# A change to a kernel

A Trainium2 kernel in raw Bass. Each change is traced through the code before it is run; then its result is given, and at the end why.

## The inputs

From the reference program:

~~~python
kernel_name = 'mk_flamingo_gated_d2_seqx_r8_4b876e'
~~~

The reference program's inputs, by name, type and shape:

~~~text
x: float32 [16, 128, 128]
ctx_1024: float32 [16, 77, 128]
g_xattn: float32 [2]
g_ffn: float32 [2]
L0_xattn_W: float32 [128, 128]
L0_xattn_b: float32 [128]
L0_ffn_input_ids: int32 [2, 64]
L0_ffn_gate_w: float32 [16, 128]
L0_ffn_gate_b: float32 [16]
L0_ffn_w13: float32 [16, 128, 128]
L0_ffn_w2: float32 [16, 128, 64]
L0_ffn_w13_s: float32 [128, 128]
L0_ffn_w2_s: float32 [128, 64]
L1_xattn_Wq: float32 [128, 128]
L1_xattn_bq: float32 [128]
L1_xattn_Wk: float32 [128, 128]
L1_xattn_bk: float32 [128]
L1_xattn_Wv: float32 [128, 128]
L1_xattn_bv: float32 [128]
L1_xattn_Wo: float32 [128, 128]
L1_xattn_bo: float32 [128]
L1_ffn_router_w: float32 [8, 128]
L1_ffn_up_proj: float32 [8, 128, 256]
L1_ffn_down_proj: float32 [8, 128, 128]
~~~

## The kernel

This version passes the check below. Parts that the changes do not touch are left out, as marked.

~~~python
from contextlib import ExitStack
import concourse.bass as bass
from concourse import mybir
F32 = mybir.dt.float32
F32R = mybir.dt.float32r
ALU = mybir.AluOpType
ACT = mybir.ActivationFunctionType
AX = mybir.AxisListType.X
P = 128
NB = 16
S = 77
GB = 4
NG = NB // GB
GT = GB * P
GS = GB * S
NH, HD = 16, 8
HG = 4
NHG = NH // HG
HK = NH * S
NU = 2
UH = NH // NU
UK = UH * S
UD = UH * HD
CU = -(-UK // P)
NC = NU * CU
VW = 3 * HD
EPS = 1e-5
START = 1
LOW = -1e30
GONE = -3e30
SUB_EXP = (0, 3)
BIAS_EXP = (1, 2)
QSCALE = float(HD) ** -0.5
def chunk_rows(c):
    return min(P, UK - c % CU * P)
def chunk_col(c):
    return c // CU * UK + c % CU * P
def chunk_head(c):
    return c % CU * P // S
def value_pieces():
    out = []
    for h in range(NH):
        k = 0
        while k < S:
            at = h % UH * S + k
            n = min(S - k, P - at % P)
            out.append((h, h // UH * CU + at // P, at % P, k, n))
            k += n
    return out
class Moe:
    def __init__(self, name, phase, experts, topk, units, shared, scale, x_base, lo_base, route_base):
        self.name, self.phase, self.E, self.K = name, phase, experts, topk
        self.units, self.shared, self.scale = units, shared, scale
        self.W = experts + 8 - topk
        self.x_base, self.lo_base, self.route_base = x_base, lo_base, route_base
def flamingo(nc, x, ctx, g_xattn, g_ffn, w0, b0, gate_w, gate_b, w13, w2, w13_s, w2_s,
             wq, bq, wk, bk, wv, bv, wo, bo, router_w, up, down, ident, vs_seed, out):
    with ExitStack() as stack:
        at = [16512]
        def sb(name, shape, dt=F32, offset=None):
            size = 4
            for n in shape[1:]:
                size *= n
            if offset is None:
                offset = at[0]
                at[0] += -(-size // 32) * 32
            place[name] = offset
            return nc.alloc_sbuf_tensor_at(name, shape, dt, offset=offset)
        place = {}
        def psum(name, shape=(P, 512)):
            return stack.enter_context(nc.psum_tensor(name, list(shape), F32))
        def sem(name):
            return stack.enter_context(nc.semaphore(name))
        X = sb("X", [P, NB * P])
        xh = sb("xh", [P, 2 * GT], F32R)
        xl = sb("xl", [P, 2 * GT], F32R)
        xf = sb("xf", [P, GT], F32, place["xl"])
        KS = sb("KS", [P, NB * HK], F32R)
        wraw = sb("wraw", [P, 4, P], F32, place["KS"])
        w13raw = sb("w13raw", [P, 17 * P], F32, place["KS"] + 16 * P)
        w2raw = sb("w2raw", [P, NB * 64 + 128], F32, place["KS"] + 16 * P + 4 * 17 * P)
        VS = sb("VS", [P, NB, NC * VW])
        WBH = sb("WBH", [P, 17 * P], F32R)
        WBL = sb("WBL", [P, 17 * P], F32R)
        UPH = sb("UPH", [P, 8 * 2 * P], F32R, place["WBH"])
        UPL = sb("UPL", [P, 8 * 2 * P], F32R, place["WBL"])
        W2T = sb("W2T", [P, 9, P])
        sg = sb("sg", [P, 2, GT])
        hb = sb("hb", [P, 2, GT])
        hs = sb("hs", [64, GT])
        PX = sb("PX", [P, 2, HK], F32, place["sg"])
        kr = sb("kr", [P, NHG, NB * S])
        QS = sb("QS", [P, NHG * GT], F32R, place["kr"])
        VX = sb("VX", [P, 2 * NC * P + 320], F32, place["kr"] + 4 * NHG * GT)
        CN = sb("CN", [P, NB, P])
        upraw = sb("upraw", [P, 8 * 2 * P], F32, place["CN"])
        cT = sb("cT", [P, NB * S])
        downw = sb("downw", [P, 8, P], F32, place["cT"])
        MT = sb("MT", [P, NB * S + 48])
        pt = sb("pt", [P, NC * P], F32, place["MT"])
        Vn = sb("Vn", [P, NB, P])
        bctx = sb("bctx", [1, NB * S])
        ct = sb("ct", [P, GT], F32R, place["bctx"])
        selB = sb("selB", [P, 16, 64], F32R, place["Vn"])
        selD = sb("selD", [16, 8], F32R)
        RK = sb("RK", [P, NHG, 6, 32], F32R)
        RQ = sb("RQ", [P, NHG, 5, 32], F32R, None)
        I = sb("I", [P, P])
        xn = sb("xn", [P, GT])
        WX = sb("WX", [P, 3, P])
        WQH = sb("WQH", [P, P], F32R)
        WQL = sb("WQL", [P, P], F32R)
        W0 = sb("W0", [P, P])
        graw = sb("graw", [24, P])
        GWH = sb("GWH", [P, 24], F32R)
        GWL = sb("GWL", [P, 24], F32R)
        kf = sb("kf", [P, GS], F32, place["sg"])
        kh = sb("kh", [P, GS], F32R, place["sg"] + 1 * 1280)
        kl = sb("kl", [P, GS], F32R, place["sg"] + 2 * 1280)
        PA = sb("PA", [P, GS], F32, place["sg"] + 3 * 1280)
        ptA = sb("ptA", [S, GT], F32, place["sg"] + 4 * 1280)
        qf = sb("qf", [P, GT], F32, place["W2T"])
        qh = sb("qh", [P, GT], F32R, place["W2T"] + 4 * GT)
        qf0 = sb("qf0", [P, GT], F32, place["MT"])
        qh0 = sb("qh0", [P, GT], F32R, place["MT"] + 4 * GT)
        sumT = sb("sumT", [P, P], F32, place["Vn"])
        recT = sb("recT", [P, P], F32, place["Vn"] + 4 * P)
        OTs = sb("OTs", [P, P], F32, place["Vn"] + 8 * P)
        bvr = sb("bvr", [P, P])
        tgbo = sb("tgbo", [P, P])
# ... lines 131 to 142 left out
        cmx = sb("cmx", [P, NHG, HG])
        lgT = sb("lgT", [16, GT], F32, place["bctx"] + 4 * GT)
        ql = sb("ql", [P, GT], F32R, place["lgT"])
        lgt = sb("lgt", [P, GB, 16])
        score = sb("score", [P, GB, 16])
        valsB = sb("valsB", [P, GB, 20])
        valsD = sb("valsD", [P, GB, 14])
        repB = sb("repB", [P, GB, 20])
        repD = sb("repD", [P, GB, 14])
        top = sb("top", [P, GB, 8])
        keepB = sb("keepB", [P, GB, 8])
        keepD = sb("keepD", [P, GB, 8])
        rsm = sb("rsm", [P, 2, GB])
        comb = sb("comb", [P, GB, 16])
        CH = sb("CH", [P, GB, 32], F32R)
        assert at[0] <= 229344, at[0]
        bank = [psum(f"bank{i}") for i in range(5)]
        Ybank = psum("Ybank", (P, 2 * 512))
        Tb = psum("Tb")
        bC = [Ybank[:, 0:GT], Ybank[:, GT:2 * GT], bank[4], Tb]
        bOut = [bank[3], Ybank[:, GT:2 * GT]]
        bR0 = [Ybank[:, 0:GT], Tb[:]]
        bVn = [Ybank[:, 0:GT], Ybank[:, GT:2 * GT], bank[3], bank[4]]
        Gb, Ub, Cb = bank[0:2], bank[2:4], bank[4]
        in_id, in_ctx, in_x0, in_x, in_small, in_w, in_w0, in_b0, in_gw, in_col = map(sem, (
            "in_id", "in_ctx", "in_x0", "in_x", "in_small", "in_w", "in_w0", "in_b0", "in_gw", "in_col"))
        gw_hi, sel_rdy = sem("gw_hi"), sem("sel_rdy")
        in_w13, in_w2, in_up, in_seed, in_vs = map(sem, ("in_w13", "in_w2", "in_up", "in_seed", "in_vs"))
        built = sem("built")
        d_set = sem("d_set")
        tg_rdy = sem("tg_rdy")
        su_mm, su_a, su_d = map(sem, ("su_mm", "su_a", "su_d"))
        stats, aggr, var_rdy, rstd_rdy, xn_rdy, xnT, xh_rdy, xl_rdy, x_done = map(sem, (
            "stats", "aggr", "var_rdy", "rstd_rdy", "xn_rdy", "xnT", "xh_rdy", "xl_rdy", "x_done"))
        a_sc, a_max, a_exp, a_ptr, a_ptc, a_sum, a_rec, a_r, a_pv = map(sem, (
            "a_sc", "a_max", "a_exp", "a_ptr", "a_ptc", "a_sum", "a_rec", "a_r", "a_pv"))
        v_mm, v_done, k_mm, k_f, k_h, k_l, rk_mm, kr_done, ks_done = map(sem, (
            "v_mm", "v_done", "k_mm", "k_f", "k_h", "k_l", "rk_mm", "kr_done", "ks_done"))
        route = {n: sem("route_" + n) for n in (
            "mm", "act", "lgT", "exp", "mx", "sub", "score", "vals", "top", "keep", "rep", "msk", "w", "sum", "rec",
            "comb", "hi", "lo", "tr", "rdy")}
        q_mm, q_f, q_h, q_l, qs_mm, qs_done, bo_add = map(sem, (
            "q_mm", "q_f", "q_h", "q_l", "qs_mm", "qs_done", "bo_add"))
        c_sc, c_mx, c_sub, c_exp, c_tr, c_ev, c_pv, c_sum, c_rs, c_norm, c_wo, c_fin = map(sem, (
            "c_sc", "c_mx", "c_sub", "c_exp", "c_tr", "c_ev", "c_pv", "c_sum", "c_rs", "c_norm", "c_wo", "c_fin"))
        vs_zero, vx_rdy, wo_rdy = sem("vs_zero"), sem("vx_rdy"), sem("wo_rdy")
        sh_up, sh_silu, sh_hid = map(sem, ("sh_up", "sh_silu", "sh_hid"))
        up_split, centred = sem("up_split"), sem("centred")
        stored = sem("stored")
        mB = Moe("B", 1, 16, 4, 8, 1, 2.5, 4, 0, 0)
        mD = Moe("D", 3, 8, 2, 8, 0, 1.0, 8, 8, 4)
        for m in (mB, mD):
            m.g_done, m.u_done = sem(m.name + "_gate"), sem(m.name + "_up")
            m.c_done, m.dn = sem(m.name + "_spread"), sem(m.name + "_down")
            m.s_done, m.t2 = sem(m.name + "_silu"), sem(m.name + "_gated")
            m.h_done = sem(m.name + "_hidden")
        mB.wh, mB.wl, mB.wd, mB.sel, mB.vals, mB.rep, mB.keep = WBH, WBL, W2T, selB, valsB, repB, keepB
        mD.wh, mD.wl, mD.wd, mD.sel, mD.vals, mD.rep, mD.keep = UPH, UPL, downw, selD, valsD, repD, keepD
        mB.gcol, mB.ucol = (lambda k: k * P), (lambda k: (8 + k) * P)
        mD.gcol, mD.ucol = (lambda k: 2 * k * P), (lambda k: (2 * k + 1) * P)
        mB.gw, mD.gw = 0, 16
        mB.crow, mD.crow = 96, 0
        mB.spread = lambda k: selB[96:P, 2 * k:2 * k + 2, :].rearrange("p e i -> p (e i)")
        mD.spread = lambda k: selD[:, k:k + 1].to_broadcast([16, P])
        mB.tg, mD.tg = 2, 3
        passed = {e: sem(f"passed_{n}") for e, n in (
            (nc.vector, "dve"), (nc.tensor, "pe"), (nc.gpsimd, "pool"))}
        def wait_apart(eng, semaphore, value):
            eng.wait_ge(semaphore, value)
            eng.sem_inc(passed[eng], 1)
        def slot(g):
            return (g % 2) * GT
        def used(g, k):
            return not (isinstance(g, int) and g == 0 and k < 2)
        pieces = value_pieces()
        block = stack.enter_context(nc.Block())
        @block.sync
        def _(sp):
            def load_x(g, signal):
                sp.dma_start(X[:, g * GT:(g + 1) * GT].rearrange("p (b d) -> p b d", b=GB),
                             x[g * GB:(g + 1) * GB].rearrange("b t d -> t b d")).then_inc(signal, 16)
# ... lines 224 to 244 left out
            sp.wait_ge(v_done, NG)
            for h, c, row, key, n in pieces:
                col = c * VW + (h % UH - chunk_head(c)) * HD
                sp.dma_start(VS[row:row + n, :, col:col + HD],
                             Vn[key:key + n, :, h * HD:(h + 1) * HD]).then_inc(in_vs, 16)
            sp.wait_ge(a_pv, START + NG)
            sp.wait_ge(rk_mm, START + NG * NHG)
# ... lines 252 to 256 left out
                sp.dma_start(VX[:, n * NC * P:(n + 1) * NC * P], vs_seed).then_inc(in_seed, 16)
            for g in range(NG):
                sp.wait_ge(x_done, START + mD.x_base + g + 1)
                sp.dma_start(out[g * GB:(g + 1) * GB].rearrange("b t d -> t b d"),
                             X[:, g * GT:(g + 1) * GT].rearrange("p (b d) -> p b d", b=GB)).then_inc(stored, 16)
            sp.wait_ge(stored, 16 * NG)
        @block.gpsimd
        def _(pool):
            nc.gpsimd.memset(mhalf[:], -0.5)
            nc.gpsimd.memset(valsB[:], LOW)
            nc.gpsimd.memset(valsD[:], LOW)
            nc.gpsimd.memset(keepB[:], LOW)
            nc.gpsimd.memset(keepD[:], LOW)
            nc.gpsimd.memset(RK[:].bitcast(F32), 0.0)
            nc.gpsimd.memset(RQ[:].bitcast(F32), 0.0)
            nc.gpsimd.memset(ones[:], 1.0).then_inc(built, 1)
            pool.dma_start(graw[0:16, :], gate_w).then_inc(in_gw, 16)
            pool.dma_start(graw[16:24, :], router_w).then_inc(in_gw, 16)
            pool.dma_start(cols[:, 0:1], b0.unsqueeze(1)).then_inc(in_b0, 16)
            for dst, src in ((tg[:, 0:2], g_xattn), (tg[:, 2:4], g_ffn)):
                pool.dma_start(dst, src.partition_broadcast(P)).then_inc(in_small, 16)
            def inv_std(n):
                pool.wait_ge(var_rdy, n)
                nc.gpsimd.tensor_tensor(rstd[:], ve[:], mhalf[:], ALU.pow).then_inc(rstd_rdy, 1)
            def spread_keys(g, split_terms):
                for s in split_terms:
                    keys = kr[:, s, bass.ds(g * GS, GS)].rearrange("p (b k) -> p b k", b=GB)
                    dst = KS[:, bass.ds(g * (GB * HK), GB * HK)].rearrange(
                        "p (b s h k) -> p b s h k", b=GB, s=NHG, h=HG)[:, :, s]
                    for h in range(HG):
                        nc.gpsimd.tensor_tensor(dst[:, :, h], keys,
                                                mask4[:, h:h + 1].unsqueeze(2).to_broadcast([P, GB, S]),
                                                ALU.mult).then_inc(ks_done, 1)
            pool.wait_ge(built, 1)
            inv_std(1)
            for dst, src in ((bvr[:], bv), (tgbo[:], bo), (gbr[:], gate_b)):
                pool.dma_start(dst, src.partition_broadcast(P)).then_inc(in_small, 16)
            nc.gpsimd.memset(VS[:], 0.0).then_inc(vs_zero, 1)
            with pool.Fori(1, NG - 1) as g:
                inv_std(g + 1)
# ... lines 297 to 313 left out
            def split_up(n):
                part = bass.ds(n * 512, 512)
                nc.gpsimd.tensor_copy(UPH[:, part], upraw[:, part]).then_inc(up_split, 1)
                wait_apart(pool, up_split, 2 * n + 1)
                nc.gpsimd.tensor_tensor(UPL[:, part], upraw[:, part], UPH[:, part].bitcast(F32),
                                        ALU.subtract).then_inc(up_split, 1)
            def add_bo(g):
                wait_apart(pool, xn_rdy, 2 * NG + g + 1)
                xg = X[:, bass.ds(g * GT, GT)].rearrange("p (b d) -> p b d", b=GB)
                nc.gpsimd.tensor_tensor(xg, xg, tgbo[:].unsqueeze(1).to_broadcast([P, GB, P]),
                                        ALU.add).then_inc(bo_add, 1)
            def norm_apply(n, g):
                wait_apart(pool, xnT, n - 1)
                rows = [xn[:].rearrange("p (b d) -> p b d", b=GB),
                        X[:, bass.ds(g * GT, GT)].rearrange("p (b d) -> p b d", b=GB)]
                nc.gpsimd.tensor_tensor(rows[0], rows[1], mv[:, :, 0:1].to_broadcast([P, GB, P]),
                                        ALU.subtract).then_inc(centred, 1)
                wait_apart(pool, centred, n - 2 * NG - 1)
                nc.gpsimd.tensor_tensor(rows[0], rows[0], rstd[:].unsqueeze(2).to_broadcast([P, GB, P]),
                                        ALU.mult).then_inc(xn_rdy, 1)
# ... lines 334 to 348 left out
            def c_body(g, last):
                for t in range(GB):
                    if not (last and t == GB - 1):
                        place_values(GB * g + t + 1, (t + 1) % 2)
                    if t == 0:
                        add_bo(g)
                    if t == 1:
                        split_up(g)
                    if t == GB - 1 and not last:
                        inv_std(2 * NG + 3 + g)
                        norm_apply(2 * NG + 3 + g, (g + 2) % NG)
            pool.wait_ge(in_seed, 32)
            pool.wait_ge(in_vs, 16 * len(pieces))
            place_values(0, 0, first=True)
            inv_std(2 * NG + 2)
            norm_apply(2 * NG + 2, 1)
            pool.wait_ge(mB.dn, START + NG * mB.units)
            pool.wait_ge(in_up, 32)
            with pool.Fori(0, NG - 1) as g:
# ... lines 368 to 372 left out
        def _(pe):
# ... lines 374 to 390 left out
            for g in range(NG):
                pe.wait_ge(su_a, g + 1)
                mm(bank[g][:, 0:GS], W0[:], cT[:, g * GS:(g + 1) * GS], start=True, stop=True).then_inc(su_mm, 1)
            pe.wait_ge(in_b0, 16)
            for g in range(NG):
# ... lines 396 to 411 left out
            def norm_T(n):
                pe.wait_ge(xn_rdy, n)
                for t in range(GB):
                    i = tr(Tb[:, t * P:(t + 1) * P], xn[:, t * P:(t + 1) * P], I[:])
                i.then_inc(xnT, 1)
# ... lines 417 to 434 left out
            def a_scores(g):
                pe.wait_ge(xh_rdy, g + 1)
                mm(Ybank[:, bass.ds(slot(g), GS)], ones[0:1, :], bctx[0:1, bass.ds(g * GS, GS)], start=True, stop=False,
                   skip_group_check=True)
                for t in range(GB):
                    i = mm(Ybank[:, bass.ds(slot(g) + t * S, S)], xf[:, t * P:(t + 1) * P],
                           MT[:, bass.ds(g * GS + t * S, S)], start=False, stop=t == GB - 1, skip_group_check=True)
                i.then_inc(a_sc, 1)
            def a_keys(g):
                mm(bK[:, 0:GS], WX[:, 0, :], cT[:, bass.ds(g * GS, GS)], start=True, stop=True).then_inc(k_mm, 1)
            def a_repeat(g, terms):
                if terms[0] == 0:
                    pe.wait_ge(k_l, g + 1)
                for s in terms:
                    pe.wait_ge(kr_done, START + NHG * g + max(0, s - 1))
                    mm(bV[s % 2][:, 0:GS], RK[:, s, 2:6, :].rearrange("p a b -> p (a b)"), kh[:], start=True, stop=False)
                    mm(bV[s % 2][:, 0:GS], RK[:, s, 0:4, :].rearrange("p a b -> p (a b)"), kl[:],
                       start=False, stop=True).then_inc(rk_mm, 1)
            def a_probs_T(g):
                pe.wait_ge(a_exp, g + 1)
                pe.wait_ge(a_ptc, START + g)
                for t in range(GB):
                    i = tr(bT[0:S, t * P:(t + 1) * P], PA[:, t * S:(t + 1) * S], I[:])
                i.then_inc(a_ptr, 1)
            def a_mix(g):
                pe.wait_ge(a_ptc, START + g + 1)
                pe.wait_ge(x_done, START + g)
                for t in range(GB):
                    i = mm(bO[:, t * P:(t + 1) * P], ptA[:, t * P:(t + 1) * P],
                           CN[0:S, bass.ds(g * GB + t, 1), :].rearrange("p a d -> p (a d)"), start=True, stop=True)
                i.then_inc(a_pv, 1)
# ... lines 466 to 472 left out
            def a_body(g, scores, norm):
                if scores:
                    a_scores(g + 1)
                a_mix(g)
                if norm:
                    norm_T(g + 3)
                a_repeat(g, (0, 1))
                a_probs_T(g + 1)
                a_keys(g + 1)
                a_repeat(g, (2, 3))
            def split3(dst, w, col, xs, inc):
                for n, (wp, xp) in enumerate(((w[0], xh), (w[0], xl), (w[1], xh))):
                    i = mm(dst, wp[:, col:col + P], xp[:, bass.ds(xs, GT)], start=n == 0, stop=n == 2)
                i.then_inc(inc, 1)
            def m_gate(m, g, k):
                split3(Gb[k % 2][:], (m.wh, m.wl), m.gcol(k), slot(g), m.g_done)
            def m_linear(m, g, k):
                split3(Ub[k % 2][:], (m.wh, m.wl), m.ucol(k), slot(g), m.u_done)
            def m_up(m, g, k, ring=True):
                if ring:
                    pe.wait_ge(m.t2, m.units * g + k - 1)
                if k == 0:
                    pe.wait_ge(xl_rdy, m.lo_base + g + 1)
                m_gate(m, g, k)
                m_linear(m, g, k)
            def m_spread(m, g, k):
                pe.wait_ge(m.h_done, START + m.units * g + k)
                if k == 0:
                    pe.wait_ge(route["rdy"], m.route_base + g + 1)
                mm(Cb[:], m.spread(k), ct[m.crow:m.crow + 2 * m.E, :], start=True, stop=True).then_inc(m.c_done, 1)
            def m_down(m, g, k):
                if k == m.units:
                    wait_apart(pe, sh_hid, g + 1)
                else:
                    wait_apart(pe, m.h_done, START + m.units * g + k + 1)
                if k == 0:
                    pe.wait_ge(x_done, START + m.x_base + g - 1)
                rows = slice(0, 64) if k == m.units else slice(0, P)
                for t in range(GB):
                    lhs = hs[rows, t * P:(t + 1) * P] if k == m.units else hb[:, k % 2, t * P:(t + 1) * P]
                    i = mm(Ybank[:, bass.ds(slot(g) + t * P, P)], lhs, m.wd[rows, k, :],
                           start=(k == 0 and t == 0), stop=k == m.units - 1, skip_group_check=True)
                if k < m.units:
                    i.then_inc(m.dn, 1)
            def m_logits(m, g):
                pe.wait_ge(xl_rdy, m.lo_base + g + 1)
                for n, (wp, xp) in enumerate(((GWH, xh), (GWH, xl), (GWL, xh))):
                    i = mm(Tb[0:m.E, :], wp[:, m.gw:m.gw + m.E], xp[:, bass.ds(slot(g), GT)], start=n == 0, stop=n == 2)
                i.then_inc(route["mm"], 1)
            def m_logits_T(m, g):
                wait_apart(pe, route["act"], m.route_base + g + 1)
                for t in range(GB):
                    i = tr(Tb[:, t * m.E:(t + 1) * m.E], lgT[0:m.E, t * P:(t + 1) * P], I[0:m.E, 0:m.E])
                i.then_inc(route["lgT"], 1)
            def m_route_T(m, g):
                pe.wait_ge(route["lo"], m.route_base + g + 1)
                for t in range(GB):
                    i = tr(Tb[0:2 * m.E, t * P:(t + 1) * P], CH[:, t, 0:2 * m.E].bitcast(F32), I[:])
                i.then_inc(route["tr"], 1)
            def m_body(m, g, nxt, then=None):
                more = nxt is not None and nxt[1] is m
                m_spread(m, g, 0)
                route_next = nxt is not None and nxt[1] is not None
                for k in range(m.units):
                    if k == m.units - 1 and route_next:
                        m_route_T(nxt[1], nxt[2])
                    if k + 2 < m.units:
                        m_up(m, g, k + 2)
                    elif more:
                        m_up(m, g + 1, k + 2 - m.units)
                    if k == 0 and m.shared:
                        split3(Tb[:], (m.wh, m.wl), 2 * m.units * P, slot(g), sh_up)
                    if k + 1 < m.units:
                        m_spread(m, g, k + 1)
                    if k == 4 and route_next:
                        m_logits_T(nxt[1], nxt[2])
                    m_down(m, g, k)
                    if k == 1 and m.shared:
                        m_down(m, g, m.units)
                    if k == 1 and nxt is not None:
                        norm_T(nxt[0])
                    if k == 3 and route_next:
                        m_logits(nxt[1], nxt[2])
                    if then:
                        then(k)
            a_probs_T(0)
            a_keys(0)
            with pe.Fori(0, NG - 2) as g:
                a_body(g, True, True)
            pe.wait_ge(sel_rdy, 1)
            a_body(NG - 2, True, True)
            m_logits(mB, 0)
            a_mix(NG - 1)
            m_logits_T(mB, 0)
            a_repeat(NG - 1, range(NHG))
            m = mB
            pe.wait_ge(kr_done, START + NG * NHG)
            m_up(m, 0, 0, ring=False)
            m_route_T(m, 0)
            m_up(m, 0, 1, ring=False)
            pe.wait_ge(x_done, START + NG)
            m_body(m, 0, (NG + 2, m, 1))
            with pe.Fori(1, NG - 1) as g:
                m_body(m, g, (NG + g + 2, m, g + 1))
            bS3 = [bank[0], bank[1], bank[2], bank[0]]
            bP = [bank[4], Ybank[:, 0:GT], bank[4]]
            def c_query(g):
                pe.wait_ge(xl_rdy, NG + g + 1)
                for n, (wp, xp) in enumerate(((WQH, xh), (WQH, xl), (WQL, xh))):
                    i = mm(Tb[:], wp[:], xp[:, bass.ds(slot(g), GT)], start=n == 0, stop=n == 2)
                i.then_inc(q_mm, 1)
            def c_repeat(g, s):
                if s == 0:
                    pe.wait_ge(q_l, g + 1)
                pe.wait_ge(qs_done, NHG * g + s)
                mm(Tb[:], RQ[:, s, 1:5, :].rearrange("p a b -> p (a b)"), qh[:], start=True, stop=False)
                mm(Tb[:], RQ[:, s, 0:4, :].rearrange("p a b -> p (a b)"), ql[:],
                   start=False, stop=True).then_inc(qs_mm, 1)
            def c_repeat_first(s):
                if s == 0:
                    pe.wait_ge(q_l, 1)
                if s >= 2:
                    pe.wait_ge(qs_done, s - 1)
                mm(bR0[s % 2], RQ[:, s, 1:5, :].rearrange("p a b -> p (a b)"), qh0[:], start=True, stop=False)
                mm(bR0[s % 2], RQ[:, s, 0:4, :].rearrange("p a b -> p (a b)"), ql[:],
                   start=False, stop=True).then_inc(qs_mm, 1)
            def c_scores(g, t, s, first=False):
# ... lines 600 to 602 left out
                if s == 0:
                    pe.wait_ge(c_sub, len(SUB_EXP) * n)
                if s == 1 and not (t == 0 and first):
                    pe.wait_ge(c_exp, NHG * n - 1)
                if s == 3:
                    pe.wait_ge(c_sub, len(SUB_EXP) * n + 1)
                q = QS[:, s * GT + t * P:s * GT + (t + 1) * P]
                mm(bS3[s][:, 0:HG * S], q, KS[:, bass.ds(n * HK + s * HG * S, HG * S)],
                   start=True, stop=True).then_inc(c_sc, 1)
            need = [2, 4, 4]
            def c_transpose(g, t, r):
                n = GB * g + t
                pe.wait_ge(c_exp, NHG * n + need[r])
                pe.wait_ge(c_ev, START + 3 * n + (1 if r == 2 else 0))
                for c in range(4 * r, min(NC, 4 * r + 4)):
                    w = chunk_rows(c)
                    i = tr(bP[r][0:w, c % 4 * P:c % 4 * P + P], PX[:, t % 2, chunk_col(c):chunk_col(c) + w], I[:])
                i.then_inc(c_tr, 1)
# ... lines 621 to 636 left out
            def c_project(g, t):
                n = GB * g + t
                pe.wait_ge(c_norm, START + n + 1)
                mm(bOut[t % 2][:, 2 * P:3 * P], OTs[:], WX[:, 2, :], start=True, stop=True).then_inc(c_wo, 1)
            def c_body(g, first, last):
                for t in range(GB):
# ... lines 643 to 683 left out
            def c_ahead(k):
# ... lines 685 to 692 left out
                if k == mB.units - 1:
                    pe.wait_ge(ks_done, NG * NHG * HG)
                    pe.wait_ge(mB.h_done, START + mB.units * (NG - 1) + mB.units)
                    for s in range(3):
                        c_scores(0, 0, s, first=True)
# ... lines 698 to 714 left out
        def _(act):
            A = nc.scalar.activation
# ... lines 717 to 745 left out
            def norm_hi(n, dst):
                act.wait_ge(xnT, n)
                A(dst, Tb[:], ACT.Copy).then_inc(xh_rdy, 1)
            norm_hi(2, xf[:])
            def a_exps(g):
                act.wait_ge(a_max, g + 1)
                act.wait_ge(a_ptr, START + g)
                for t in range(GB):
                    i = A(PA[:, t * S:(t + 1) * S], Ybank[:, bass.ds(slot(g) + t * S, S)], ACT.Exp,
                          bias=amax[:, t:t + 1])
                i.then_inc(a_exp, 1)
            def a_probs(g):
                act.wait_ge(a_ptr, START + g + 1)
                act.wait_ge(a_pv, START + g)
                A(ptA[:], bank[1][0:S, :], ACT.Copy).then_inc(a_ptc, 1)
            def a_body(g, nxt, more):
                act.wait_ge(k_mm, g + 1)
                A(kf[:], bank[2][:, 0:GS], ACT.Identity, bias=cols[:, 2:3]).then_inc(k_f, 1)
                act.wait_ge(k_f, g + 1)
                act.wait_ge(rk_mm, START + NHG * g)
                A(kh[:], kf[:], ACT.Copy).then_inc(k_h, 1)
                if more:
                    a_exps(g + 1)
                else:
                    m_route_act(mB, 0)
                for s in range(NHG):
                    act.wait_ge(rk_mm, START + NHG * g + s + 1)
                    A(kr[:, s, bass.ds(g * GS, GS)], bank[3 * (s % 2)][:, 0:GS], ACT.Copy).then_inc(kr_done, 1)
                    if s == 0 and nxt is not None:
                        norm_hi(g + 3, nxt)
                    if s == 1 and more:
                        a_probs(g + 1)
            def m_silu(m, g, k):
                act.wait_ge(m.g_done, m.units * g + k + 1)
                if used(g, k):
                    act.wait_ge(m.h_done, START + m.units * g + k - 1)
                A(sg[:, k % 2, :], Gb[k % 2][:], ACT.Silu).then_inc(m.s_done, 1)
            def m_route_act(m, g):
                act.wait_ge(route["mm"], m.route_base + g + 1)
                if m is mB:
                    A(lgT[0:m.E, :], Tb[0:m.E, :], ACT.Tanh, scale=0.5).then_inc(route["act"], 1)
                else:
                    A(lgT[0:m.E, :], Tb[0:m.E, :], ACT.Copy).then_inc(route["act"], 1)
            def m_route_exp(m, g):
                if m is mD:
                    act.wait_ge(route["sub"], g + 1)
                    A(score[:, :, 0:8], lgt[:, :, 0:8], ACT.Exp).then_inc(route["exp"], 1)
            def m_route_copy(m, g):
                act.wait_ge(route["tr"], m.route_base + g + 1)
                A(ct[m.crow:m.crow + 2 * m.E, :], Tb[0:2 * m.E, :], ACT.Copy).then_inc(route["rdy"], 1)
            def m_body(m, g, nxt, then=None, begun=0):
                for k in range(m.units):
                    if k >= begun:
                        m_silu(m, g, k)
                    if then:
                        then(k)
                    if nxt is not None and k == 2:
                        norm_hi(nxt[0], xh[:, bass.ds(slot(nxt[2]), GT)])
                    if nxt is not None and nxt[1] is not None and k == 4:
                        m_route_act(nxt[1], nxt[2])
                    if nxt is not None and nxt[1] is not None and k == 5:
                        m_route_exp(nxt[1], nxt[2])
                    if nxt is not None and nxt[1] is not None and k == m.units - 1:
                        m_route_copy(nxt[1], nxt[2])
                    if k == 1 and m.shared:
                        act.wait_ge(sh_up, g + 1)
                        if used(g, 0):
                            act.wait_ge(m.dn, START + m.units * (g - 1) + 3)
                        A(hs[:], Tb[64:P, :], ACT.Silu).then_inc(sh_silu, 1)
# ... lines 815 to 827 left out
            def c_query(g, to=qf):
                act.wait_ge(q_mm, g + 1)
                if to is qf:
                    act.wait_ge(q_l, g)
                A(to[:], Tb[:], ACT.Identity, bias=cols[:, 1:2], scale=QSCALE).then_inc(q_f, 1)
            def c_repeat(g, s, src=Tb):
                act.wait_ge(qs_mm, NHG * g + s + 1)
                A(QS[:, s * GT:(s + 1) * GT], src[:], ACT.Copy).then_inc(qs_done, 1)
            bSa = [bank[0], bank[1], bank[2], bank[0]]
            def c_exps(g, t, s, first=False):
# ... lines 838 to 846 left out
                else:
                    act.wait_ge(c_sub, len(SUB_EXP) * n + SUB_EXP.index(s) + 1)
                    i = A(p, p, ACT.Exp)
                i.then_inc(c_exp, 1)
            bPa = [bank[4], Ybank[:, 0:GT], bank[4]]
            def c_copy(g, t, r):
                n = GB * g + t
                act.wait_ge(c_tr, START + 3 * n + r + 1)
                act.wait_ge(c_pv, START + n)
                w = min(NC, 4 * r + 4) * P - 4 * r * P
                A(pt[:, 4 * r * P:4 * r * P + w], bPa[r][:, 0:w], ACT.Copy).then_inc(c_ev, 1)
            def c_sums(g, t):
                n = GB * g + t
                act.wait_ge(c_pv, START + n + 1)
                act.wait_ge(c_rs, START + n)
                A(sumT[0:UD, :], bOut[t % 2][UD:P, 0:P], ACT.Copy)
                A(sumT[UD:P, :], bOut[t % 2][0:UD, P:2 * P], ACT.Copy).then_inc(c_sum, 1)
# ... lines 864 to 885 left out
            def c_ahead(k):
                if k == 4:
                    c_query(0, qf0)
                if k == 6:
                    act.wait_ge(ks_done, NG * NHG * HG)
                    c_repeat(0, 0, bR0[0])
                    c_repeat(0, 1, bR0[1])
                if k == 7:
                    c_repeat(0, 2, bR0[0])
                    c_repeat(0, 3, bR0[1])
# ... lines 896 to 912 left out
        def _(dve):
            V = nc.vector
            for s in (x_done, mB.h_done, mD.h_done, c_norm, c_fin, c_rs):
                dve.sem_inc(s, START)
            dve.wait_ge(in_id, 16)
# ... lines 918 to 923 left out
            V.tensor_reduce(mask4[:], I[:].rearrange("p (t h d) -> p h t d", t=4, h=HG), mybir.AxisListType.XY,
                            ALU.add).then_inc(d_set, 1)
            def xt(g, t):
                return X[:, bass.ds(g * GT + t * P, P)]
            def norm_stats(n, g):
                for t in range(GB):
                    i = V.bn_stats(st[:, t, :], xt(g, t))
                i.then_inc(stats, 1)
                wait_apart(dve, stats, n)
                for t in range(GB):
                    i = V.bn_aggr(mv[:, t, :], st[:, t, :])
                i.then_inc(aggr, 1)
                dve.wait_ge(aggr, n)
                V.tensor_scalar(ve[:], mv[:, :, 1], EPS, None, ALU.add).then_inc(var_rdy, 1)
            def norm_apply(n, g, first=False):
                dve.wait_ge(rstd_rdy, n)
                if not first:
                    dve.wait_ge(xnT, n - 1)
                for t in range(GB):
                    i = V.tensor_scalar(xn[:, t * P:(t + 1) * P], xt(g, t), mv[:, t, 0:1], rstd[:, t:t + 1],
                                        ALU.subtract, ALU.mult)
                i.then_inc(xn_rdy, 1)
            def norm_lo(n, g):
                dve.wait_ge(xh_rdy, n)
                V.tensor_tensor(xl[:, bass.ds(slot(g), GT)], Tb[:], xh[:, bass.ds(slot(g), GT)].bitcast(F32),
                                ALU.subtract).then_inc(xl_rdy, 1)
            dve.wait_ge(in_x0, 16)
            norm_stats(1, 0)
            norm_apply(1, 0, first=True)
            V.tensor_tensor(selD[:], I[0:16, 0:8], I[0:16, 8:16], ALU.add)
            V.tensor_tensor(selB[96:P], I[96:P, 96:112].unsqueeze(2).to_broadcast([32, 16, 64]),
                            I[96:P, 112:P].unsqueeze(2).to_broadcast([32, 16, 64]), ALU.add).then_inc(sel_rdy, 1)
            dve.wait_ge(su_a, 6)
            V.tensor_tensor(WQL[:], bank[4][:, 0:P], WQH[:].bitcast(F32), ALU.subtract).then_inc(su_d, 1)
            dve.wait_ge(su_mm, 6)
            V.tensor_copy(GWH[:], Tb[:, 0:24]).then_inc(gw_hi, 1)
            dve.wait_ge(gw_hi, 1)
            V.tensor_tensor(GWL[:], Tb[:, 0:24], GWH[:].bitcast(F32), ALU.subtract).then_inc(su_d, 1)
            for g in range(NG):
                dve.wait_ge(su_mm, 11 + g)
                V.tensor_copy(bctx[0:1, g * GS:(g + 1) * GS], bC[g][0:1, 0:GS]).then_inc(su_d, 1)
            for n in range(5):
                dve.wait_ge(su_a, 11 + n)
                w = (min(17, 4 * n + 4) - 4 * n) * P
                c = 4 * n * P
# ... lines 969 to 971 left out
            def values(g):
                dve.wait_ge(v_mm, g + 1)
                V.tensor_tensor(Vn[0:S, g * GB:(g + 1) * GB, :], bVn[g][0:S, :].rearrange("p (b d) -> p b d", b=GB),
                                bvr[0:S, :].unsqueeze(1).to_broadcast([S, GB, P]), ALU.add).then_inc(v_done, 1)
            norm_stats(2, 1)
            dve.wait_ge(in_small, 16 * 5)
# ... lines 978 to 980 left out
            def a_maxima(g):
                dve.wait_ge(a_sc, g + 1)
                sc = Ybank[:, bass.ds(slot(g), GS)].rearrange("p (t k) -> p t k", t=GB)
                V.tensor_reduce(amax[:], sc, AX, ALU.max, negate=True).then_inc(a_max, 1)
            def a_body(g, nxt, more, stats_of=None):
                dve.wait_ge(a_exp, g + 1)
                V.reduce_sum(asum[:, 0, :], PA[:].rearrange("p (t k) -> p t k", t=GB), AX).then_inc(a_sum, 1)
                if more and nxt is not None:
                    norm_apply(g + 3, nxt)
                    a_maxima(g + 1)
                dve.wait_ge(k_h, g + 1)
                V.tensor_tensor(kl[:], kf[:], kh[:].bitcast(F32), ALU.subtract).then_inc(k_l, 1)
                dve.wait_ge(a_sum, g + 1)
                V.reciprocal(asum[:, 1, :], asum[:, 0, :]).then_inc(a_rec, 1)
                if stats_of is not None:
                    norm_stats(g + 4, stats_of)
                dve.wait_ge(a_rec, g + 1)
                V.tensor_scalar(asum[:, 2, :], asum[:, 1, :], tg[:, 0:1], None, ALU.mult).then_inc(a_r, 1)
                if not more:
                    route_vals(mB, 0)
                    route_pick(mB, 0)
                    route_weights(mB, 0)
                dve.wait_ge(a_r, g + 1)
                dve.wait_ge(a_pv, START + g + 1)
                for t in range(GB):
                    i = V.scalar_tensor_tensor(out=xt(g, t), in0=bank[4][:, t * P:(t + 1) * P],
                                               scalar=asum[:, 2, t:t + 1], in1=xt(g, t), op0=ALU.mult, op1=ALU.add)
                i.then_inc(x_done, 1)
            def route_vals(m, g):
                n = m.route_base + g + 1
                if m is mB:
                    dve.wait_ge(route["lgT"], n)
                    V.tensor_scalar(score[:], Tb[:, 0:GB * 16].rearrange("p (t e) -> p t e", t=GB), 0.5, 0.5, ALU.mult, ALU.add).then_inc(route["score"], 1)
                    dve.wait_ge(route["score"], n)
                    V.tensor_tensor(m.vals[:, :, 0:m.E], score[:], gbr[:].unsqueeze(1).to_broadcast([P, GB, 16]),
                                    ALU.add).then_inc(route["vals"], 1)
                else:
                    dve.wait_ge(route["exp"], g + 1)
                    V.tensor_copy(m.vals[:, :, 0:m.E], score[:, :, 0:8]).then_inc(route["vals"], 1)
            def route_sub(g):
                dve.wait_ge(route["lgT"], mD.route_base + g + 1)
                lg = Tb[:, 0:GB * 8].rearrange("p (t e) -> p t e", t=GB)
                V.reduce_max(rsm[:, 0, :], lg, AX).then_inc(route["mx"], 1)
                dve.wait_ge(route["mx"], g + 1)
                V.tensor_tensor(lgt[:, :, 0:8], lg, rsm[:, 0, :].unsqueeze(2).to_broadcast([P, GB, 8]),
                                ALU.subtract).then_inc(route["sub"], 1)
            def route_pick(m, g):
                n = m.route_base + g + 1
                wait_apart(dve, route["vals"], n)
                for t in range(GB):
                    i = V.max(top[:, t, :], m.vals[:, t, :])
                i.then_inc(route["top"], 1)
                dve.wait_ge(route["top"], n)
                V.tensor_copy(m.keep[:, :, 0:m.K], top[:, :, 0:m.K]).then_inc(route["keep"], 1)
                wait_apart(dve, route["keep"], n)
                for t in range(GB):
                    i = V.match_replace(m.rep[:, t, :], m.keep[:, t, :], m.vals[:, t, :], GONE)
                i.then_inc(route["rep"], 1)
            def route_weights(m, g):
                n = m.route_base + g + 1
                E = m.E
# ... lines 1042 to 1058 left out
            def m_hidden(m, g, k):
                dve.wait_ge(m.s_done, m.units * g + k + 1)
                dve.wait_ge(m.u_done, m.units * g + k + 1)
                V.tensor_tensor(sg[:, k % 2, :], sg[:, k % 2, :], Ub[k % 2][:], ALU.mult).then_inc(m.t2, 1)
                dve.wait_ge(m.t2, m.units * g + k + 1)
                dve.wait_ge(m.c_done, m.units * g + k + 1)
                if used(g, k):
                    dve.wait_ge(m.dn, START + m.units * g + k - 1)
                V.tensor_tensor(hb[:, k % 2, :], sg[:, k % 2, :], Cb[:], ALU.mult).then_inc(m.h_done, 1)
            def m_update(m, g):
                dve.wait_ge(m.dn, START + m.units * (g + 1))
                for t in range(GB):
                    i = V.scalar_tensor_tensor(out=xt(g, t), in0=Ybank[:, bass.ds(slot(g) + t * P, P)],
                                               scalar=tg[:, m.tg:m.tg + 1], in1=xt(g, t), op0=ALU.mult, op1=ALU.add)
                i.then_inc(x_done, 1)
            def m_body(m, g, nxt, then=None):
                for k in range(m.units):
                    m_hidden(m, g, k)
                    if then:
                        then(k)
                    if k == 1 and m.shared:
                        dve.wait_ge(sh_silu, g + 1)
                        V.tensor_tensor(hs[:], hs[:], Tb[0:64, :], ALU.mult).then_inc(sh_hid, 1)
                    if k == 3 and used(g, 0):
                        m_update(m, g - 1)
                    if nxt is None:
                        continue
                    n, nm, ng = nxt
                    if k == 0:
                        norm_stats(n, ng)
                    if k == 1:
                        norm_apply(n, ng)
                    if k == 2:
                        norm_lo(n, ng)
                    if nm is mD and k == 4:
                        route_sub(ng)
                    if nm is not None and k == 4 + (nm is mD):
                        route_vals(nm, ng)
                    if nm is not None and k == 5:
                        route_pick(nm, ng)
                    if nm is not None and k == 6:
                        route_weights(nm, ng)
                if then:
                    then(m.units)
            a_maxima(0)
            values(2)
            values(3)
            dve.wait_ge(tg_rdy, 1)
            V.tensor_scalar(WX[:, 2, :], WX[:, 2, :], tg[:, 1:2], None, ALU.mult).then_inc(wo_rdy, 1)
            V.tensor_scalar(tgbo[:], tgbo[:], tg[:, 1:2], None, ALU.mult).then_inc(d_set, 1)
            norm_stats(3, 2)
            with dve.Fori(0, NG - 3) as g:
                a_body(g, g + 2, True, g + 3)
            dve.wait_ge(x_done, START + 1)
            a_body(NG - 3, NG - 1, True, 0)
            a_body(NG - 2, 0, True)
            norm_lo(NG + 1, 0)
            a_body(NG - 1, None, False)
            m = mB
            m_body(m, 0, (NG + 2, m, 1))
            with dve.Fori(1, NG - 1) as g:
                m_body(m, g, (NG + g + 2, m, g + 1))
            def c_split_high(g, whole=qf, high=qh):
                dve.wait_ge(q_f, g + 1)
                dve.wait_ge(qs_mm, NHG * g)
                V.tensor_copy(high[:], whole[:]).then_inc(q_h, 1)
            def c_split_low(g, whole=qf, high=qh):
                dve.wait_ge(q_h, g + 1)
                V.tensor_tensor(ql[:], whole[:], high[:].bitcast(F32), ALU.subtract).then_inc(q_l, 1)
            bSd = [bank[0], bank[1], bank[2], bank[0]]
            def c_max(g, t, s):
                n = GB * g + t
                dve.wait_ge(c_sc, NHG * n + s + 1)
                V.tensor_reduce(cmx[:, s, :], bSd[s][:, 0:HG * S].rearrange("p (h k) -> p h k", h=HG), AX, ALU.max,
                                negate=True).then_inc(c_mx, 1)
            def c_center(g, t, s, first=False):
                n = GB * g + t
                dve.wait_ge(c_mx, NHG * n + s + 1)
                if not first:
                    dve.wait_ge(c_tr, START + 3 * n - 3)
                V.tensor_tensor(PX[:, t % 2, s * HG * S:(s + 1) * HG * S].rearrange("p (h k) -> p h k", h=HG),
                                bSd[s][:, 0:HG * S].rearrange("p (h k) -> p h k", h=HG),
                                cmx[:, s, :].unsqueeze(2).to_broadcast([P, HG, S]), ALU.add).then_inc(c_sub, 1)
            def c_reciprocal(g, t):
                n = GB * g + t
                dve.wait_ge(c_sum, n + 1)
                V.reciprocal(recT[:], sumT[:]).then_inc(c_rs, 1)
            def c_normalize(g, t):
                n = GB * g + t
                dve.wait_ge(c_rs, START + n + 1)
                dve.wait_ge(c_wo, START + n)
                V.tensor_tensor(OTs[0:UD, :], bOut[t % 2][0:UD, 0:P], recT[0:UD, :], ALU.mult)
                V.tensor_tensor(OTs[UD:P, :], bOut[t % 2][UD:P, P:2 * P], recT[UD:P, :],
                                ALU.mult).then_inc(c_norm, 1)
            def c_final(g, t):
                n = GB * g + t
                if t == 0:
                    dve.wait_ge(bo_add, g + 1)
                dve.wait_ge(c_wo, START + n + 1)
                V.tensor_tensor(xt(g, t), bOut[t % 2][:, 2 * P:3 * P], xt(g, t), ALU.add).then_inc(c_fin, 1)
            def c_body(g, first, last):
                for t in range(GB):
# ... lines 1161 to 1194 left out
            def c_ahead(k):
                if k == 4:
                    c_split_high(0, qf0, qh0)
                    c_split_low(0, qf0, qh0)
                if k == mB.units:
                    for s in range(3):
                        c_max(0, 0, s)
                        if s in SUB_EXP:
                            c_center(0, 0, s, first=True)
# ... lines 1204 to 1221 left out
_INS = ['x', 'ctx_1024', 'g_xattn', 'g_ffn', 'L0_xattn_W', 'L0_xattn_b', 'L0_ffn_gate_w', 'L0_ffn_gate_b',
# ... lines 1223 to 1225 left out
def kernel(**inputs):
# ... lines 1227 to 1237 left out
    for name in _INS + list(consts):
        a = _np.ascontiguousarray(consts[name] if name in consts else inputs[name])
        arrays[f"in_{name}"] = a
        args.append(nc.dram_tensor(f"in_{name}", a.shape, _mybir.dt.from_np(a.dtype), kind="ExternalInput").ap())
    args.append(nc.dram_tensor("out_x", (NB, P, P), _mybir.dt.float32, kind="ExternalOutput").ap())
# ... lines 1243 to 1246 left out
~~~

## The check

Each version is built for the chip and then run in the instruction-level simulator with its race detector on. The run must end, and the outputs must be finite and agree with the reference within bounds. A version can fail by a data race, a semaphore race, a deadlock, NaN or inf, wrong values, a read of memory that it has not written, or a refusal by the build. The simulator fills memory that was never written with NaN and refuses most reads of bytes that still belong to an earlier tile. The race detector takes semaphore waits and drains, with what follows from them, as order. Queue order serves between TensorE's matmuls and transposes, except in the row-tile case below; on another engine it does not order a compute instruction's write after an earlier compute instruction's read, whatever the distance. It also counts as data races, when nothing orders them, two engines on one PSUM bank and 32-partition quadrant, reads included; two matmuls from different row tiles of one tiling mode into one bank and quadrant; and two Pool instructions in which different Q7 cores both read or both write the same 16 partitions, the cores being counted from each operand's start partition. A wait on an engine's compute instruction covers its earlier compute instructions. Most reads of SBUF or PSUM bytes last written under another tensor's name are refused, padding included.

## Change 1, to the kernel above

~~~diff
--- before.py
+++ after.py
@@ -100,9 +100,8 @@
         pt = sb("pt", [P, NC * P], F32, place["MT"])
         Vn = sb("Vn", [P, NB, P])
         bctx = sb("bctx", [1, NB * S])
-        ct = sb("ct", [P, GT], F32R, place["bctx"])
         selB = sb("selB", [P, 16, 64], F32R, place["Vn"])
-        selD = sb("selD", [16, 8], F32R)
+        selD = sb("selD", [P, 8], F32R)
         RK = sb("RK", [P, NHG, 6, 32], F32R)
         RQ = sb("RQ", [P, NHG, 5, 32], F32R, None)
         I = sb("I", [P, P])
@@ -155,6 +154,7 @@
         rsm = sb("rsm", [P, 2, GB])
         comb = sb("comb", [P, GB, 16])
         CH = sb("CH", [P, GB, 32], F32R)
+        ct = sb("ct", [P, GT], F32R)
         assert at[0] <= 229344, at[0]
         bank = [psum(f"bank{i}") for i in range(5)]
         Ybank = psum("Ybank", (P, 2 * 512))
@@ -166,7 +166,7 @@
         Gb, Ub, Cb = bank[0:2], bank[2:4], bank[4]
         in_id, in_ctx, in_x0, in_x, in_small, in_w, in_w0, in_b0, in_gw, in_col = map(sem, (
             "in_id", "in_ctx", "in_x0", "in_x", "in_small", "in_w", "in_w0", "in_b0", "in_gw", "in_col"))
-        gw_hi, sel_rdy = sem("gw_hi"), sem("sel_rdy")
+        gw_hi, sel_rdy, sel_zero = sem("gw_hi"), sem("sel_rdy"), sem("sel_zero")
         in_w13, in_w2, in_up, in_seed, in_vs = map(sem, ("in_w13", "in_w2", "in_up", "in_seed", "in_vs"))
         built = sem("built")
         d_set = sem("d_set")
@@ -202,8 +202,8 @@
         mD.gcol, mD.ucol = (lambda k: 2 * k * P), (lambda k: (2 * k + 1) * P)
         mB.gw, mD.gw = 0, 16
         mB.crow, mD.crow = 96, 0
-        mB.spread = lambda k: selB[96:P, 2 * k:2 * k + 2, :].rearrange("p e i -> p (e i)")
-        mD.spread = lambda k: selD[:, k:k + 1].to_broadcast([16, P])
+        mB.spread = lambda k: selB[:, 2 * k:2 * k + 2, :].rearrange("p e i -> p (e i)")
+        mD.spread = lambda k: selD[:, k:k + 1].to_broadcast([P, P])
         mB.tg, mD.tg = 2, 3
         passed = {e: sem(f"passed_{n}") for e, n in (
             (nc.vector, "dve"), (nc.tensor, "pe"), (nc.gpsimd, "pool"))}
@@ -269,6 +269,8 @@
             nc.gpsimd.memset(keepD[:], LOW)
             nc.gpsimd.memset(RK[:].bitcast(F32), 0.0)
             nc.gpsimd.memset(RQ[:].bitcast(F32), 0.0)
+            nc.gpsimd.memset(ct[:].bitcast(F32), 0.0)
+            nc.gpsimd.memset(selD[:].bitcast(F32), 0.0)
             nc.gpsimd.memset(ones[:], 1.0).then_inc(built, 1)
             pool.dma_start(graw[0:16, :], gate_w).then_inc(in_gw, 16)
             pool.dma_start(graw[16:24, :], router_w).then_inc(in_gw, 16)
@@ -499,7 +501,7 @@
                 pe.wait_ge(m.h_done, START + m.units * g + k)
                 if k == 0:
                     pe.wait_ge(route["rdy"], m.route_base + g + 1)
-                mm(Cb[:], m.spread(k), ct[m.crow:m.crow + 2 * m.E, :], start=True, stop=True).then_inc(m.c_done, 1)
+                mm(Cb[:], m.spread(k), ct[:], start=True, stop=True).then_inc(m.c_done, 1)
             def m_down(m, g, k):
                 if k == m.units:
                     wait_apart(pe, sh_hid, g + 1)
@@ -571,6 +573,7 @@
             m_route_T(m, 0)
             m_up(m, 0, 1, ring=False)
             pe.wait_ge(x_done, START + NG)
+            pe.wait_ge(sel_zero, 1)
             m_body(m, 0, (NG + 2, m, 1))
             with pe.Fori(1, NG - 1) as g:
                 m_body(m, g, (NG + g + 2, m, g + 1))
@@ -950,7 +953,7 @@
             dve.wait_ge(in_x0, 16)
             norm_stats(1, 0)
             norm_apply(1, 0, first=True)
-            V.tensor_tensor(selD[:], I[0:16, 0:8], I[0:16, 8:16], ALU.add)
+            V.tensor_tensor(selD[0:16, :], I[0:16, 0:8], I[0:16, 8:16], ALU.add)
             V.tensor_tensor(selB[96:P], I[96:P, 96:112].unsqueeze(2).to_broadcast([32, 16, 64]),
                             I[96:P, 112:P].unsqueeze(2).to_broadcast([32, 16, 64]), ALU.add).then_inc(sel_rdy, 1)
             dve.wait_ge(su_a, 6)
@@ -1114,6 +1117,8 @@
             a_body(NG - 2, 0, True)
             norm_lo(NG + 1, 0)
             a_body(NG - 1, None, False)
+            dve.wait_ge(in_vs, 16 * len(pieces))
+            V.memset(selB[0:96].rearrange("p e i -> p (e i)").bitcast(F32), 0.0).then_inc(sel_zero, 1)
             m = mB
             m_body(m, 0, (NG + 2, m, 1))
             with dve.Fori(1, NG - 1) as g:
~~~

### Trace

1. The hunks in order.
 - Allocation: `ct` leaves `place["bctx"]`. `selD` grows from 16 to 128 partitions, still 32 bytes each.
 - `ct` gets its own 2048 bytes per partition, after `CH`.
 - A new semaphore, `sel_zero`.
 - `mB.spread` takes all 128 rows of `selB`; `mD.spread` takes 128 rows of `selD`.
 - Pool zeroes `ct` and `selD` before `ones`.
 - `m_spread` streams `ct[:]` instead of `ct[m.crow:m.crow + 2 * m.E, :]`, into `Cb` (bank4).
 - PE waits `sel_zero` >= 1 before the first `m_body`.
 - DVE writes `selD[0:16, :]`.
 - DVE waits `in_vs` and zeroes `selB[0:96]`, which lies over `Vn`.

2. Does the space still fit? Bytes from 16512: X 8192 (24704), xh and xl 8192 (32896), KS 78848 (111744), VS 16*240*4 = 15360 (127104), WBH and WBL 17408 (144512), W2T 4608 (149120), sg, hb and hs 10240 (159360), kr 19712 (179072), CN 8192 (187264), cT 4928 (192192), MT 5120 (197312), Vn 8192 (205504), bctx 4928 (210432), selD 32, RK 3072, RQ 2560 (216096), I 512, xn 2048, WX 1536 (220192), WQH, WQL, W0 and graw 2048 (222240), GWH and GWL 192, bvr and tgbo 1024 (223456).
 Lines 131 to 142 are left out. The names used but not declared elsewhere are twelve: gbr, cols, tg, mhalf, ones, st, mv, ve, rstd, amax, asum, mask4. By their uses: ones 512, st 96, gbr 64, asum 64, and eight of 32, which is 992 (224448).
 Then cmx 64, lgt and score 512, vals and rep 1088, top and keeps 384, rsm 32, comb 256, CH 512 give 227296. Adding `ct` at 2048 gives 229344, and the assertion is `at[0] <= 229344`. It holds with no byte to spare, the widths of the hidden twelve being inferred from use.

3. Who writes `ct` before the first full read? Pool's `nc.gpsimd.memset(ct[:].bitcast(F32), 0.0)` fills all 128 partitions under the name `ct`. ACT then writes rows 96 to 127 with `A(ct[m.crow:m.crow + 2 * m.E, :], ...)`. Is ACT ordered after the memset? The `built` increment and Pool's later `rstd_rdy` increment follow it on Pool. DVE waits `rstd_rdy` 1 in `norm_apply(1, 0)`, increments `xn_rdy`, PE's `norm_T` waits that, and ACT's copy waits `route["tr"]` from PE. A wait on a compute instruction covers the engine's earlier compute instructions, so the write follows the memset and the first spread follows both through `route["rdy"]`.

4. `selD`: Pool zeroes 128 rows, then DVE writes rows 0 to 15. DVE has already waited `rstd_rdy` 1, which Pool increments after `pool.wait_ge(built, 1)`, so the two writes are ordered. `sel_rdy` is on the next DVE instruction and PE waits it, which covers `selD`. Both Pool memsets start at partition 0, so the Q7 core for each partition is the same in both.

5. `selB` rows 0 to 95: bytes 0 to 4095 of Vn, so batches 0 to 7 of the values. Those are read by the SP transfers `Vn[key:key + n, :, ...]`. Could the memset destroy them early? `dve.wait_ge(in_vs, 16 * len(pieces))` is the full count of every such transfer, and the Trainium skill says that only the full count of a DMA semaphore means all data has landed. That total leaves no partial mixture of completions to satisfy the wait. SP itself waited `v_done` NG = 4, so DVE's own writes to Vn are also covered.

6. Can that wait hang? SP's transfers need `v_done` 4, which DVE gives with `values(2)` and `values(3)` before the a_bodies. SP's waits on `a_pv` and `rk_mm` come after the piece transfers. Pool's VS memset comes before its first loop. PE, before `sel_zero`, already waits `x_done` START + NG, which is DVE's last a_body, directly ahead of the new wait. Nothing that SP's piece transfers need waits on `sel_zero`. No cycle in the printed lines.

7. First spread of mB: k = 0 reads `selB[:, 0:2, :]`, 128 rows by 128 columns. Rows 96 to 127 come from the earlier `tensor_tensor`, rows 0 to 95 from the memset, both under the name `selB`. PE waits `sel_rdy` and `sel_zero` before any `m_spread`, since spreads are issued only in `m_body`. Columns for k = 7 are experts 14 and 15, inside 16. The VectorE memset on partitions 0 to 95 uses a 32-bit view of 1024 elements, a plain SBUF write. The F32R operand zeroed through an F32 view is the same form as `RK`, which feeds `a_repeat`.

8. Values in phase B: rows 0 to 95 of both operands are zero, so the product gains only zeros; all eight units of each g agree with the old 32-row sum. In a middle trip, g = 2, ACT rewrites only rows 96 to 127.

9. Values in phase D: `ct[0:16]` is rewritten, and rows 96 to 127 still hold the last mB weights. Is that stale data a fault? `selD` rows 16 to 127 are zero, and the stale weights were finite router weights that phase B used, so they contribute 0. Rows 16 to 95 remain zero. The broadcast `selD[:, k:k + 1]` names k = 0 to 7 of 8 columns.

10. Write after read on `ct`: a spread now reads rows that another phase writes. In `m_body`, spread 7 is issued at k = 6, ahead of `m_route_T` at k = 7. ACT's copy waits `route["tr"]`, and the skill says that MATMULs complete in program order, so every earlier spread has finished. The first mD copy also waits a later `tr`, after all mB spreads. Part of PE's phase C code is left out, but the wait is on the printed copy.

11. Later owners of the Vn bytes: `sumT`, `recT` and `OTs`. ACT writes `sumT` after `c_pv`, which PE increments after all mB spreads and after its `sel_zero` wait; that orders both the memset and the reads. `recT` follows `c_sum`, and `OTs` follows `c_rs`. Each is written over all 128 partitions before it is read.

12. PE tiles and banks: the spread now covers all row groups instead of rows 96 to 127 or 0 to 15, still into bank4 with `start=True, stop=True`. `c_done` and the `h_done` wait still guard `Cb`. bctx and lgT lose an overlay and no wait was removed.

13. Weighing: no fault was followed to a failure. The riskiest new access is the memset of `selB[0:96]` over live `Vn`, closed by `dve.wait_ge(in_vs, 16 * len(pieces))` and `pe.wait_ge(sel_zero, 1)`. What doubt remains lies in the space sum, which meets the limit exactly through inferred widths. The forecast is a pass.

Verdict before the run: it passes the check (chance of passing: 84 in 100).

### Result

The version passed the check. It also gave the right result on a Trainium2 chip.

## Why change 1 passed

A near version read memory that it had not written, or went out of bounds:

~~~text
RuntimeError: Attempt to read data for sbuf tensor ct_78 (id: 35) accessed memory that's potentially conflicting with
  - bctx_77 (line 68, 
~~~

From that version to this one:

~~~diff
--- before.py
+++ after.py
@@ -101,5 +101,4 @@
         Vn = sb("Vn", [P, NB, P])
         bctx = sb("bctx", [1, NB * S])
-        ct = sb("ct", [P, GT], F32R, place["bctx"])
         selB = sb("selB", [P, 16, 64], F32R, place["Vn"])
         selD = sb("selD", [P, 8], F32R)
@@ -156,4 +155,5 @@
         comb = sb("comb", [P, GB, 16])
         CH = sb("CH", [P, GB, 32], F32R)
+        ct = sb("ct", [P, GT], F32R)
         assert at[0] <= 229344, at[0]
         bank = [psum(f"bank{i}") for i in range(5)]
~~~

The full-height read `mm(Cb[:], m.spread(k), ct[:], ...)` could most easily have broken on `ct`. It is kept right by `ct = sb("ct", [P, GT], F32R)`, which gives `ct` its own bytes. There Pool's `nc.gpsimd.memset(ct[:].bitcast(F32), 0.0)` writes all 128 rows, and afterwards only ACT's copies into `ct`, waiting `route["tr"]`, change them.

The near version kept `place["bctx"]`. DVE writes `bctx[0:1, ...]`, all 1232 floats of row 0, after Pool's early memset. `ct` is the first 512 floats of that row. Phase B's ACT copy refills only rows 96 to 127, so row 0 was last written as `bctx`. The message names `ct_78` against `bctx_77`; its reading instruction is not printed, but likely it is the first spread.

The rule comes from the check: most reads of bytes last written under another tensor's name are refused. The kernel before the change had the same overlay, protected by `ct[m.crow:m.crow + 2 * m.E, :]`: rows 96 to 127 in phase B, then rows 0 to 15 after ACT rewrote them.

In the near version row 0 of `selB` is zero, so a finite `bctx` would add nothing. On a chip it would likely do no harm; not run.

The trace in hindsight. The forecast was right. Step 3 decided it, with step 1's note that `ct` leaves `place["bctx"]`: the memset covers all rows under the name `ct`. The trace never said that the old address would have left row 0 holding `bctx`, which is what the near version shows.

One step is false. Step 12 says "bctx and lgT lose an overlay", but `ct` filled bytes 0 to 2047 from `bctx`, and `lgT` starts at 4 * GT = 2048, so only `bctx` was overlaid.

The space sum recounts to 229344, equal to the limit. It rested on inferred widths in left-out lines; the pass settles that the assertion holds. Step 11 rested on the `c_pv` increment, which is left out.

To carry over. When a matmul's read of an overlaid tile widens from the rows just written to all 128, check every added row for a later write under the other tensor's name, even if an early memset covered it and the other operand is zero there.
